# A change to a kernel

A Trainium2 kernel in raw Bass. Each change is traced through the code before it is run; then its result is given, and at the end why.

## The inputs

From the reference program:

~~~python
kernel_name = 'mk_seq_postln_d1_jaxref_r8_d1e1ea'
~~~

The reference program's inputs, by name, type and shape:

~~~text
L0_attn_x: float32 [2, 1024, 256]
L0_attn_wq_w: float32 [256, 256]
L0_attn_wq_b: float32 [256]
L0_attn_wk_w: float32 [64, 256]
L0_attn_wk_b: float32 [64]
L0_attn_wv_w: float32 [64, 256]
L0_attn_wv_b: float32 [64]
L0_attn_cp_w: float32 [256, 256]
L0_attn_cp_b: float32 [256]
L0_ffn_gate_w: float32 [16, 256]
L0_ffn_gate_b: float32 [16]
L0_ffn_w1_shared: float32 [256, 176]
L0_ffn_w2_shared: float32 [176, 256]
L0_ffn_w3_shared: float32 [256, 176]
L0_ffn_w1_routed: float32 [16, 256, 176]
L0_ffn_w2_routed: float32 [16, 176, 256]
L0_ffn_w3_routed: float32 [16, 256, 176]
~~~

## The kernel

This version passes the check below. Parts that the changes do not touch are left out, as marked.

~~~python
from contextlib import ExitStack
import concourse.bass as bass
import numpy as np
from concourse import mybir
F32 = mybir.dt.float32
F32R = mybir.dt.float32r
BF16 = mybir.dt.bfloat16
U16 = mybir.dt.uint16
U32 = mybir.dt.uint32
ALU = mybir.AluOpType
ACT = mybir.ActivationFunctionType
AX_X = mybir.AxisListType.X
P = 128
B, T, C = 2, 1024, 256
NH, G = 16, 4
NKV = NH // G
HD = C // NH
KVW = NKV * HD
KC = C // P
TT = T // P
HALF = 512
NHALF = T // HALF
TH = HALF // P
NE, HID, TOPK = 16, 176, 4
HALL = (NE + 1) * HID
NCH = -(-HALL // P)
NCR = NE * HID // P
LAST = HALL - (NCH - 1) * P
EPS = 1e-5
NEG = -1e30
I32 = mybir.dt.int32
GROUPS = B * T // HALF
PROBROWS = 3 * NE
PAIRS = ((0, 0), (0, 1), (0, 2), (1, 0), (1, 1), (2, 0))
ROWS = len(PAIRS) * HD
MROWS = 2
QROWS = ROWS + MROWS
NSLOT = 3
NPROB = 3
assert NHALF * NKV == TT
NREST = 4
WLOADS, WLOADS1, WLOADS2 = 7, 3, 4
NT = B * TT
NX = NE + 1
KA, KB, KB2 = P, HID - P, 64
REG = B * T + P
META = 3 * TOPK
ROW = C + META
NTILE = 2 * -(-(B * T * TOPK // P + NE) // 2)
NRP = NTILE // 2
NSHP = NT // 2
EARLY = NSHP - TH // 2
NPAIR = NRP + NSHP
FAR = B * T * TOPK
NXS, NYS, NSEL, AHEAD = 3, 2, 6, 3
HEADGROUPS = [(b, q, g) for b in range(B) for q in range(NHALF) for g in range(NKV)]
NK = len(HEADGROUPS)
def max_units(q):
    if q:
        return [(i, (h,), (i + 1) * P, 2 * HALF) for i in range(TH, TT) for h in range(G)]
    units = [(0, (0, 1, 2, 3), P, P), (1, (0, 1, 2, 3), 2 * P, 2 * P)]
    for i in (2, 3):
        units += [(i, (0, 1), (i + 1) * P, HALF), (i, (2, 3), (i + 1) * P, HALF)]
    return units
def exp_steps(q):
    return [(j, max(0, P * (j - TH * q)), j >= TH * q) for j in range(TH * (q + 1))]
def first_items(b):
    items = [("xT", b, k, 0) for k in range(KC)] + [("proj", b, 0, 0), ("proj", b, 1, 0)]
    items += [("xT", b, k, 1) for k in range(KC)]
    if b == 0:
        items = [("wT", 0), ("wT", 1)] + items + [("wT", 2)]
    return items + [("v", b), ("proj", b, 2, 0)]
def later_items(b):
    return [("proj", b, m, 1) for m in range(KC + 1)] + ([("wT", 3)] if b == 0 else [])
def rows_items(b, q):
    items = []
    for s in range(TH + 3):
        for lag, name in ((0, "yT"), (1, "cp"), (2, "ln"), (3, "x1T")):
            if 0 <= s - lag < TH:
                items.append((name, b, q * TH + s - lag))
    return items + [("gate", b, q), ("route", b, q), ("rank", b, q)]
S_KINDS = ("proj", "v", "smax", "mrow", "norm", "cp", "gate", "rank", "list")
T_KINDS = ("wT", "xT", "st", "yT", "x1T")
STEPS = [(k, n) for k, (_, q, _) in enumerate(HEADGROUPS) for n in range(len(exp_steps(q)))]
STEP_NO = {s: n for n, s in enumerate(STEPS)}
HOP = 0.2
LAND = 2.3
# ... lines 88 to 101 left out
    if kind in ("st", "pv"):
# ... lines 103 to 107 left out
def plan(pace=1.0, lead=4):
    seq, done = [], {}
    clock = {"pe": 8.0, "act": 8.0, "dve": 10.0, "sp": 8.0, "pool": 8.0}
    rings = {"T": [], "S": []}
    def ready(item):
        kind = item[0]
# ... lines 114 to 178 left out
        if kind in S_KINDS and len(rings["S"]) >= 2:
            at_ = max(at_, rings["S"][-2])
        if kind in T_KINDS and len(rings["T"]) >= 3:
# ... lines 182 to 187 left out
        kind = item[0]
        if kind in ("split", "evac"):
# ... lines 190 to 194 left out
        if kind in ("kload", "qload"):
# ... lines 196 to 198 left out
        kind = item[0]
# ... lines 200 to 208 left out
        if kind in T_KINDS:
            rings["T"].append(end + HOP)
        if kind in S_KINDS:
# ... lines 212 to 219 left out
        elif kind in ("kload", "qload"):
# ... lines 221 to 225 left out
        elif kind in ("ln", "gate"):
# ... lines 227 to 254 left out
    while any(streams):
        best = None
        for rank, stream in enumerate(streams):
# ... lines 258 to 268 left out
            key = (wait if wait > 0.05 else 0.0, rank)
            if best is None or key < best[0]:
                best = (key, stream)
        item = best[1].pop(0)
        put(item)
    return seq
def weight_units():
    first = [("wA", 3 * c, min(3 * c + 3, NX)) for c in range(6)]
    loads = {k: [first[k]] for k in range(6)}
    loads[8] = [("wU", 0), ("wU", 1)]
    loads[9] = [("wU", 2), ("wU", 3), ("wB", 0, 3)]
    loads[10] = [("wU", 4), ("wB", 3, 6), ("wB", 6, 9)]
    loads[11] = [("wU", 5), ("wB", 9, 12)]
    loads[12] = [("wU", 6), ("wB", 12, 15)]
    loads[13] = [("wU", 7), ("wU", 8), ("wB", 15, NX)]
    loads[14] = [("wU", 9)]
    return loads
def with_weights(seq):
    out, waiting, scatters, since = [], [], [], 0
    loads = weight_units()
    for item in seq:
# ... lines 290 to 297 left out
        if item[0] == "rank":
            scatters += [("scat",) + item[1:] + (n,) for n in range(TH * TOPK)]
            since = 0
        if scatters and since % 6 == 5:
            out.append(scatters.pop(0))
    return out + [("wsplit",) + u for u in waiting] + scatters
LASTU = [("wU", s) for s in range(10, NX)]
def rows_steps():
    b, q = B - 1, NHALF - 1
    steps = []
    for s in range(TH + 3):
        steps.append([(name, b, q * TH + s - lag) for lag, name in ((0, "yT"), (1, "cp"), (2, "ln"), (3, "x1T"))
                      if 0 <= s - lag < TH])
    steps += [[("gate", b, q)], [("route", b, q)], [("rank", b, q)], [("list",)]]
    return steps
SEQ = with_weights(plan())
STEPS_LATE = rows_steps()
LATE = [item for step in STEPS_LATE for item in step]
FIRST = [item for step in STEPS_LATE[:-3] for item in step]
SLOTS = {(-2, 1): STEPS_LATE[-3], (-1, 1): STEPS_LATE[-2], (0, 1): STEPS_LATE[-1]}
def late(i, second):
    return SLOTS.get((i, second), [])
def count(*kinds):
    return {item: n + 1 for n, item in enumerate(i for i in SEQ + LATE if i[0] in kinds)}
S_NO, T_NO = count(*S_KINDS), count(*T_KINDS)
BEFORE_LATE = {"S": sum(i[0] in S_KINDS for i in SEQ), "T": sum(i[0] in T_KINDS for i in SEQ)}
PV_NO, EVAC_NO = count("pv"), count("evac")
PROJ_NO, CP_NO, LN_NO = count("proj"), count("cp"), count("ln")
SEL_NO = {item: n + 1 for n, item in enumerate(
    i for i in SEQ if i[0] == "st" and i[3] == G - 1 and exp_steps(HEADGROUPS[i[1]][1])[i[2]][2])}
LASTCP, LASTRANK = ("cp", B - 1, TT - 1), ("rank", B - 1, NHALF - 1)
LAST_AT = {0: LASTU[0:2], 1: LASTU[2:4], 3: LASTU[4:6], 4: LASTU[6:]}
BASE, TOP = 16512, 229344
CONSTS = 15
QAT = (1, 2, 0)
BOUNDED = "counted on the chip from 16 experts and 80 tiles"
WORDER = [i[1:] for i in SEQ if i[0] == "wsplit"]
AORDER = [u for u in WORDER if u[0] != "wB"]
BORDER = [u for u in WORDER if u[0] == "wB"]
def attention_moe(nc, x, wq_w, wq_b, wk_w, wk_b, wv_w, wv_b, cp_w, cp_b, gate_w, gate_b,
                  w1_shared, w2_shared, w3_shared, w1_routed, w2_routed, w3_routed,
                  rot_q, rot_k, expert_of, iota_e, out):
    xs_dram = nc.dram_tensor("xs_scratch", (NX * REG, ROW), F32, kind="Internal").ap()
    y4_dram = nc.dram_tensor("y4_scratch", (FAR, C), F32, kind="Internal").ap()
    ctx = ExitStack()
    with ctx:
        def sem(name):
            return ctx.enter_context(nc.semaphore(name))
        def pb(name, shape, dt=F32, stack=ctx):
            return stack.enter_context(nc.psum_tensor(name, shape, dt))
        place = [BASE]
        def sb(name, shape, dt=F32):
            width = 2 if dt is BF16 else 4
            size = -(-int(np.prod(shape[1:])) * width // 32) * 32
            t = nc.alloc_sbuf_tensor_at(name, shape, dt, offset=place[0])
            place[0] += size
            assert place[0] <= TOP, name
            return t
        ident = sb("ident", [P, P])
# ... lines 357 to 360 left out
        eps_pow = sb("eps_pow", [P, TH])
        x1row = sb("x1row", [P, NT, ROW])
        padrow = sb("padrow", [P, ROW])
        cpb_b = sb("cpb_b", [P, C])
        gwT = sb("gwT", [P, KC, NE])
# ... lines 366 to 369 left out
        one16 = sb("one16", [P, NE])
        base = sb("base", [P, NE])
        jcol = sb("jcol", [P, 1])
        j128 = sb("j128", [P, 1])
# ... lines 374 to 377 left out
        idx = sb("idx", [P, TH, 8], U32)
        hit = sb("hit", [P, TH, TOPK, NE])
        pick = sb("pick", [P, TH, NE], BF16)
        tsum = sb("tsum", [P, TH, 1])
        trec = sb("trec", [P, TH, 1])
        slotf = sb("slotf", [P, TH, NE])
        slots = sb("slots", [P, TH, TOPK])
        slotu = sb("slotu", [P, GROUPS, TH, TOPK], U32)
        nt = sb("nt", [P, 4, NE])
        er = sb("er", [P, 4])
        rep = sb("rep", [P, 2, P])
        E_b = sb("E_b", [P, NTILE])
        EI = sb("EI", [1, NTILE], I32)
        RI = sb("RI", [1, NTILE], I32)
        BI = sb("BI", [1, NE], I32)
        MX = sb("MX", [P, G, TH])
        M2 = sb("M2", [P, MROWS, G * TH], BF16)
        MT = sb("MT", [MROWS * G * TH, P], BF16)
# ... lines 396 to 398 left out
        rs1 = sb("rs1", [P, 3, 1])
        eqs = sb("eqs", [P, NSEL, 2, TOPK])
        prs = sb("prs", [P, NSEL, 2, 2, TOPK])
        dst = sb("dst", [P, NSEL, 2], U32)
        st2 = sb("st2", [P, 2, 6])
        mv2 = sb("mv2", [P, NSHP, 2, 2])
        ve2 = sb("ve2", [P, NSHP, 2])
        rs2 = sb("rs2", [P, NSHP, 2])
        sh2 = sb("sh2", [P, NSHP, 2])
        work = place[0]
        xh = sb("xh", [P, 2, 2, KC, P], F32R)
# ... lines 410 to 419 left out
        assert work_end <= place[0]
        at_wA = place[0]
        wA = sb("wA", [P, NX, 2, C], F32R)
        weights = place[0]
        wB = sb("wB", [P, NX, C], F32R)
        wU = sb("wU", [P, NX, 2, KC, 2 * HID], F32R)
        place[0] = at_wA
        wA_raw = sb("wA_raw", [P, NX, 2, C])
        wB_raw = sb("wB_raw", [P, NX, C])
        wU_raw = sb("wU_raw", [P, NX, 2, KC, 2 * HID])
        weights_end = place[0]
        xs = sb("xs", [P, NXS, 2, ROW])
        ys = sb("ys", [P, NYS, 2, C])
        moe_end = place[0]
        place[0] = weights_end - NX * 2 * KC * 2 * HID * 4 + 2 * KC * 2 * HID * 4
        y4 = sb("y4", [P, NT, TOPK, C])
        assert place[0] <= weights_end
        place[0] = weights
        wq_n = sb("wq_n", [P, KC, C])
        wk_n = sb("wk_n", [KVW, C])
        wv_n = sb("wv_n", [KVW, C])
        cp_n = sb("cp_n", [P, KC, C])
        gw_n = sb("gw_n", [NE, C])
        rq = sb("rq", [P, KC, P])
        rk = sb("rk", [KVW, KVW])
        bq_n = sb("bq_n", [P, KC])
        bk_n = sb("bk_n", [KVW, 1])
        bv_b = sb("bv_b", [P, KVW])
        wqT = sb("wqT", [P, KC, C])
        wkT = sb("wkT", [P, KC, KVW])
        wvT = sb("wvT", [P, KC, KVW])
# ... lines 451 to 455 left out
        KS = [sb("KS0", [QROWS, NKV, T], BF16)]
        V = [sb("V0", [P, TT, NKV, 2 * HD])]
# ... lines 458 to 461 left out
        QS = sb("QS", [QROWS, NSLOT, 2 * G, HALF], BF16)
# ... lines 463 to 465 left out
        O = sb("O", [P, 2, HALF])
# ... lines 467 to 532 left out
        s_xh = sem("s_xh")
        s_xl = sem("s_xl")
        s_up = sem("s_up")
        s_h1 = sem("s_h1")
        s_z = sem("s_z")
        s_tanh = sem("s_tanh")
        s_g = sem("s_g")
        s_gT = sem("s_gT")
        s_gh = sem("s_gh")
        s_gl = sem("s_gl")
        s_down = sem("s_down")
        s_y0 = sem("s_y0")
        s_y1 = sem("s_y1")
        s_eq = sem("s_eq")
        s_sel = sem("s_sel")
        s_ysc = [sem(f"s_ysc{i}") for i in range(NYS)]
        s_y4 = [sem(f"s_y4_{i}") for i in range(NSHP)]
        s_shift = sem("s_shift")
        s_st2 = sem("s_st2")
        s_var2 = sem("s_var2")
        s_rstd2 = sem("s_rstd2")
        s_norm2 = sem("s_norm2")
        s_out = sem("s_out")
        block = ctx.enter_context(nc.Block())
        x1 = x1row[:, :, 0:C]
        ID, WT, DT = slice(C, C + TOPK), slice(C + TOPK, C + 2 * TOPK), slice(C + 2 * TOPK, ROW)
        def tile_of(b, i):
            return b * TT + i
        def shared(m):
            return m < EARLY or m >= EARLY + NRP
        def shared_pair(m):
            return m if m < EARLY else m - NRP
        def weight_part(u):
            kind = u[0]
            if kind == "wA":
                return [a[:, u[1]:u[2], n, :] for a, n in ((wA, 0), (wA, 1), (wA_raw, 1))]
            return [a[:, u[1], n, :, :] for a, n in ((wU, 0), (wU, 1), (wU_raw, 1))]
        def loads_of(u):
            return {"wA": 2 if u[1] == 0 else 1, "wB": 4 if u[1] == 0 else 2, "wU": 2}[u[0]]
        @block.sync
        def _(sp):
            def xload(b, half):
                t0 = b * T + half * HALF
                i0 = b * TT + half * TH
                sp.dma_start(x1[:, i0:i0 + TH, :],
                             x[t0:t0 + HALF, :].rearrange("(i p) c -> p i c", p=P)).then_inc(s_x[b][half], 16)
            sp.dma_start(wq_n[:, :, :], wq_w.rearrange("(m p) c -> p m c", p=P)).then_inc(s_wload, 16)
# ... lines 580 to 585 left out
            def keys_part(b, half, part):
                c = slice(half * HALF, (half + 1) * HALF)
                sp.wait_ge((s_part1, s_part2, s_part3)[part], PROJ_NO[("proj", b, 0, half)])
                if (part, half) == (0, 0):
                    sp.wait_ge(s_ones, b + 1)
                for a, pair in enumerate(PAIRS):
                    if pair[1] == part:
                        sp.dma_start(KS[b][a * HD:(a + 1) * HD, :, c], kp[:, part, c]).then_inc(s_kload[b][half], 16)
            def queries_part(s, part):
                b, q, g = HEADGROUPS[2 * s]
                m = g // 2
                sp.wait_ge((s_part1, s_part2, s_part3)[part], PROJ_NO[("proj", b, 1 + m, q)])
                for a, pair in enumerate(PAIRS):
                    if pair[0] == part:
                        sp.dma_start(QS[a * HD:(a + 1) * HD, QAT[s % NSLOT], :, :],
                                     qp[:, m, part, q * HALF:(q + 1) * HALF]).then_inc(s_qload[s % NSLOT], 16)
# ... lines 602 to 636 left out
            def run(item):
# ... lines 638 to 644 left out
                elif kind == "qload":
                    s = item[1]
                    if s >= NSLOT:
                        last = 2 * (s - NSLOT) + 1
                        sp.wait_ge(s_T, T_NO[("st", last, len(exp_steps(HEADGROUPS[last][1])) - 1, G - 1)])
                    if s:
                        for part in range(3):
                            queries_part(s, part)
                    if s == 0:
                        xload(1, 0)
                        xload(1, 1)
                    if s == 1:
                        sp.wait_ge(s_const, CONSTS)
                        sp.dma_start(xs_dram[NE * REG:NE * REG + NE * P, :].rearrange("(m p) c -> p m c", p=P),
                                     padrow[:, :].unsqueeze(1).to_broadcast([P, NE, ROW])).then_inc(s_pad, 16)
                elif kind == "mrow":
                    k = item[1]
                    sp.wait_ge(s_Sfree, S_NO[item])
                    g = HEADGROUPS[k][2]
                    sp.dma_start(QS[ROWS:QROWS, QAT[(k // 2) % NSLOT], g % 2 * G:(g % 2 + 1) * G, :]
                                 .rearrange("s h (i t) -> s (h i) t", t=P), MT[:, :]).then_inc(s_mrow, 16)
                elif kind == "wload":
                    freed(item[1:])
                    load_weights(item[1:])
            for item in SEQ:
                run(item)
            sp.wait_ge(s_pv, len(PV_NO))
            for u in LASTU[0:4]:
                load_weights(u)
            sp.wait_ge(s_S, S_NO[LASTCP])
            for u in LASTU[4:]:
                load_weights(u)
            sp.wait_ge(s_bi, 1)
            for e0 in range(0, NE, 4):
# ... lines 679 to 681 left out
                for row in rows:
                    sp.dma_start(xs_dram[bass.ds(row, P), :], padrow[:, :]).then_inc(s_pad, 16)
            sp.wait_ge(s_S, S_NO[("list",)])
            sp.wait_ge(s_Sfree, S_NO[("list",)])
            for h in range(GROUPS):
                sp.wait_ge(s_scat[h], 16 * TH * TOPK)
            sp.wait_ge(s_pad, 16 * NX)
            sp.wait_ge(s_wlob, len(BORDER))
            for n in range(NRP):
                if n % 2 == 0:
                    _, rows = nc.values_load_multi_w_load_instructions(
                        RI[0:1, 2 * n:2 * n + 4], engines=(mybir.EngineType.SP,), min_val=0, max_val=NX * REG - P,
                        skip_runtime_bounds_check_because=BOUNDED)
                if n >= NXS:
                    sp.wait_ge(s_xT, EARLY + n - NXS + 1)
                    sp.wait_ge(s_sel, n - NXS + 1)
                for t in range(2):
                    sp.dma_start(xs[:, n % NXS, t, :], xs_dram[bass.ds(rows[2 * (n % 2) + t], P), :]).then_inc(s_xs[n % NXS], 16)
            sp.wait_ge(s_up, EARLY + NRP)
            for i in range(NYS):
                sp.wait_ge(s_ysc[i], 32 * ((NRP - i + NYS - 1) // NYS))
            y4_rows = y4_dram.rearrange("(i p k) c -> p i (k c)", p=P, k=TOPK)
            for n in range(NSHP):
                sp.dma_start(y4[:, 2 * n:2 * n + 2, :, :].rearrange("p i k c -> p i (k c)"),
                             y4_rows[:, 2 * n:2 * n + 2, :]).then_inc(s_y4[n], 16)
            for n in range(NSHP):
                sp.wait_ge(s_norm2, 2 * (n + 1))
                sp.dma_start(out[2 * n * P:2 * (n + 1) * P, :].rearrange("(i p) c -> p i c", p=P),
                             x1[:, 2 * n:2 * n + 2, :]).then_inc(s_out, 16)
            sp.wait_ge(s_out, 16 * NSHP)
        @block.gpsimd
        def _(pool):
            chain = [0]
            def link(ins):
                chain[0] += 1
                ins.then_inc(s_pool, 1)
                pool.wait_ge(s_pool, chain[0])
            for m in (ident, ident_b, mask_b, padrow):
                nc.gpsimd.memset(m[:, :], 0.0).then_inc(s_const, 1)
            for m in (tri_b, ones_b):
                nc.gpsimd.memset(m[:, :], 1.0).then_inc(s_const, 1)
            pool.wait_ge(s_const, 6)
            for m in (ident, ident_b):
                nc.gpsimd.affine_select(out=m[:, :], in_=m[:, :], compare_op=ALU.not_equal, fill=1.0, base=0,
                                        pattern=[[-1, P]], channel_multiplier=1).then_inc(s_const, 1)
            nc.gpsimd.affine_select(out=mask_b[:, :], in_=mask_b[:, :], compare_op=ALU.is_ge, fill=NEG, base=0,
                                    pattern=[[-1, P]], channel_multiplier=1).then_inc(s_const, 1)
            nc.gpsimd.affine_select(out=tri_b[:, :], in_=tri_b[:, :], compare_op=ALU.is_ge, fill=0.0, base=-1,
                                    pattern=[[1, P]], channel_multiplier=-1).then_inc(s_const, 1)
            nc.gpsimd.memset(eps_pow[:, :], -0.5).then_inc(s_const, 1)
            nc.gpsimd.memset(padrow[:, ID], -1.0).then_inc(s_const, 1)
            pool.dma_start(cp_n[:, :, :], cp_w.rearrange("(m p) c -> p m c", p=P)).then_inc(s_wload2, 16)
            pool.dma_start(cpb_b[:, :], cp_b.partition_broadcast(P)).then_inc(s_wload2, 16)
            pool.dma_start(gb_b[:, :], gate_b.partition_broadcast(P)).then_inc(s_wload2, 16)
            pool.dma_start(iota_b[:, :], iota_e.partition_broadcast(P)).then_inc(s_wload2, 16)
            nc.gpsimd.iota(x1row[:, :, DT], pattern=[[P * TOPK, NT], [1, TOPK]], base=-FAR, channel_multiplier=TOPK,
                           allow_small_or_imprecise_dtypes=True).then_inc(s_const, 1)
            nc.gpsimd.iota(jcol[:, :], pattern=[[0, 1]], base=0, channel_multiplier=1,
                           allow_small_or_imprecise_dtypes=True).then_inc(s_const, 1)
            nc.gpsimd.iota(j128[:, :], pattern=[[0, 1]], base=0, channel_multiplier=P,
                           allow_small_or_imprecise_dtypes=True).then_inc(s_const, 1)
            def scatter_rows(b, q, n):
                h = b * NHALF + q
                i, k = divmod(n, TOPK)
                if n == 0:
                    pool.wait_ge(s_slot, h + 1)
                    pool.wait_ge(s_const, CONSTS)
                nc.gpsimd.indirect_dma_start(
                    xs_dram, bass.IndirectOffsetOnAxis(ap=slotu[:, h, i, k:k + 1], axis=0),
                    x1row[:, tile_of(b, q * TH + i), :], None, bounds_check=NX * REG - 1,
                    oob_is_err=False).then_inc(s_scat[h], 16)
            def run(item):
                kind = item[0]
                if kind == "split":
# ... lines 756 to 758 left out
                    part = (kp if m == 0 else qp[:, m - 1, :, :])[:, :, half * HALF:(half + 1) * HALF]
                    pool.wait_ge(s_part2, n + 1)
                    nc.gpsimd.tensor_tensor(part[:, 2, :], rest[0:rows, n % NREST, :], part[:, 1, :], ALU.subtract).then_inc(s_part3, 1)
                elif kind == "norm":
                    b, i = divmod(item[1], NHALF * NKV)
                    if item[1] == 0:
                        pool.wait_ge(s_wload2, 16 * WLOADS2)
                    if i == 0:
                        pool.wait_ge(s_T, T_NO[("xT", b, KC - 1, NHALF - 1)])
                    row = x1[:, tile_of(b, i), :]
                    nc.gpsimd.tensor_tensor(row, row, cpb_b[:, :], ALU.add).then_inc(s_res, 1)
                elif item in SEL_NO:
                    _, k, n, _ = item
                    pool.wait_ge(s_Tfree, T_NO[item])
                    blk = prob[:, (PV_NO[("pv", k, n)] - 1) % NPROB, :, 0:P]
                    nc.gpsimd.affine_select(out=blk, in_=blk, compare_op=ALU.is_ge, fill=0.0, base=0,
                                            pattern=[[0, G], [1, P]], channel_multiplier=-1).then_inc(s_diag, 1)
                elif kind == "cp":
                    n = CP_NO[item] - 1
                    pool.wait_ge(s_var, n + 1)
                    nc.gpsimd.tensor_tensor(rs1[:, n % 3, :], ve1[:, n % 3, :], eps_pow[:, 0:1], ALU.pow).then_inc(s_rstd, 1)
                elif kind == "wzero":
                    pool.wait_ge(s_part3, len(PROJ_NO))
                    pool.wait_ge(s_Sfree, max(S_NO[("v", B - 1)], S_NO[("proj", B - 1, KC, 1)]))
                    nc.gpsimd.memset(wB_raw[:, :, :], 0.0).then_inc(s_wzero, 1)
                elif kind == "wsplit":
                    u = item[1:]
                    if u[0] == "wB":
                        return
                    pool.wait_ge(s_whi, WORDER.index(u) + 1)
                    hi, lo, raw = weight_part(u)
                    nc.gpsimd.tensor_tensor(lo, raw, hi.bitcast(F32), ALU.subtract).then_inc(s_wlo, 1)
                elif kind == "scat":
                    scatter_rows(*item[1:])
                elif kind == "rank" and item in LATE:
                    for n in range(TH * TOPK):
                        scatter_rows(*item[1:], n)
            for item in SEQ:
                run(item)
            pool.wait_ge(s_pv, len(PV_NO))
            nc.gpsimd.memset(w_[:, :, :], 0.0).then_inc(s_gzero, 1)
            for item in LATE:
                run(item)
            def choose(n):
                j = n % NSEL
                pool.wait_ge(s_eq, n + 1)
                if n >= NSEL:
                    pool.wait_ge(s_y1, EARLY + n - NSEL + 1)
                    pool.wait_ge(s_y0, EARLY + n - NSEL + 1)
                link(nc.gpsimd.tensor_tensor(prs[:, j, :, :, :], xs[:, n % NXS, :, C + TOPK:ROW].rearrange("p t (a k) -> p t a k", a=2),
                                             eqs[:, j, :, :].unsqueeze(2).to_broadcast([P, 2, 2, TOPK]), ALU.mult))
                for k in (2, 1):
                    link(nc.gpsimd.tensor_tensor(prs[:, j, :, :, 0:k], prs[:, j, :, :, 0:k], prs[:, j, :, :, k:2 * k], ALU.add))
                nc.gpsimd.tensor_scalar(dst[:, j, :], prs[:, j, :, 1, 0], float(FAR), None, ALU.add).then_inc(s_sel, 1)
            def send(n):
                pool.wait_ge(s_sel, n + 1)
                for t, s in enumerate((s_y0, s_y1)):
                    pool.wait_ge(s, EARLY + n + 1)
                    nc.gpsimd.indirect_dma_start(
                        y4_dram, bass.IndirectOffsetOnAxis(ap=dst[:, n % NSEL, t:t + 1], axis=0),
                        ys[:, n % NYS, t, :], None, bounds_check=FAR - 1, oob_is_err=False).then_inc(s_ysc[n % NYS], 16)
            for n in range(AHEAD):
                choose(n)
            for n in range(NRP):
                if n + AHEAD < NRP:
                    choose(n + AHEAD)
                send(n)
            for n in range(NSHP):
                pool.wait_ge(s_var2, n + 1)
                nc.gpsimd.tensor_tensor(rs2[:, n, :], ve2[:, n, :], eps_pow[:, 0:2], ALU.pow).then_inc(s_rstd2, 1)
        @block.scalar
        def _(act):
            act.dma_start(wk_n[:, :], wk_w).then_inc(s_wload, 16)
            act.dma_start(rk[:, :], rot_k).then_inc(s_wload, 16)
            act.dma_start(bk_n[:, :], wk_b.rearrange("(p a) -> p a", a=1)).then_inc(s_wload, 16)
            act.dma_start(gw_n[:, :], gate_w).then_inc(s_wload1, 16)
# ... lines 835 to 924 left out
            def split_rows(m):
                act.wait_ge(s_xT, m + 1)
                if m >= 2:
                    act.wait_ge(s_up, m - 1)
                nc.scalar.copy(xh[:, m % 2, :, :, :], psX[:, :, :, :]).then_inc(s_xh, 1)
            def first_hidden(m):
                if m:
                    act.wait_ge(s_z, m)
                    act.wait_ge(s_tanh, m)
                act.wait_ge(s_up, m + 1)
                nc.scalar.copy(h1[:, :, :], psH[:, :, 0:HID]).then_inc(s_h1, 1)
            def tanh(m):
                if m:
                    act.wait_ge(s_g, m)
                if shared(m):
                    act.wait_ge(s_h1, m + 1)
                    src = h1
                else:
                    act.wait_ge(s_z, m + 1)
                    src = z
                nc.scalar.activation(t_[:, :, :], src[:, :, :], ACT.Tanh, scale=0.5).then_inc(s_tanh, 1)
            def split_gated(m):
                act.wait_ge(s_gT, m + 1)
                if m >= 2:
                    act.wait_ge(s_down, m - 1)
                nc.scalar.copy(gh[:, m % 2, :, :, :], psG[:, :, :, :]).then_inc(s_gh, 1)
            def scaled(m):
                if shared(m):
                    return
                n = m - EARLY
                act.wait_ge(s_down, m + 1)
                act.wait_ge(s_sel, n + 1)
                if n >= NYS:
                    act.wait_ge(s_ysc[n % NYS], 32 * (n // NYS))
                nc.scalar.activation(ys[:, n % NYS, 0, :], psY[:, 0, 0:C], ACT.Identity,
                                     scale=prs[:, n % NSEL, 0, 0, 0:1]).then_inc(s_y0, 1)
            act.wait_ge(s_pv, len(PV_NO))
            for item in FIRST:
                run(item)
            for i in range(-2, NPAIR + 2):
                if i - 2 >= 0:
                    scaled(i - 2)
                if i + 2 < NPAIR:
                    split_rows(i + 2)
                if 0 <= i + 1 < NPAIR:
                    first_hidden(i + 1)
                for item in late(i, 0):
                    run(item)
                if 0 <= i < NPAIR:
# ... lines 974 to 978 left out
                for u in LAST_AT.get(i, ()):
                    act.wait_ge(s_w[u], 32)
                    hi, lo, raw = weight_part(u)
                    nc.scalar.copy(hi, raw).then_inc(s_whi2, 1)
            for n in range(NSHP):
                act.wait_ge(s_shift, n + 1)
                for t in range(2):
                    row = x1[:, 2 * n + t, :]
                    nc.scalar.activation(row, row, ACT.Identity, scale=rs2[:, n, t:t + 1],
                                         bias=sh2[:, n, t:t + 1]).then_inc(s_norm2, 1)
        @block.vector
        def _(dve):
            chain = [0]
            def link(ins):
                chain[0] += 1
                ins.then_inc(s_dve, 1)
                dve.wait_ge(s_dve, chain[0])
# ... lines 996 to 999 left out
            dve.wait_ge(s_wload2, 16 * WLOADS2)
            nc.vector.tensor_scalar(m128[:, :], iota_b[:, :], float(P), None, ALU.mult)
            nc.vector.tensor_scalar(base[:, :], iota_b[:, :], float(REG), None, ALU.mult)
            nc.vector.tensor_scalar(regb[:, :], iota_b[:, :], float(REG), None, ALU.mult)
            link(nc.vector.tensor_scalar(gb_b[:, :], gb_b[:, :], 0.5, None, ALU.add))
            def run(item):
                kind = item[0]
# ... lines 1007 to 1011 left out
                if kind == "proj":
# ... lines 1013 to 1020 left out
                    nc.vector.scalar_tensor_tensor(out=rest[0:rows, n % NREST, :], in0=ps[0:rows, 0:HALF], scalar=bias,
                                                   in1=part[:, 0, :], op0=ALU.add, op1=ALU.subtract).then_inc(s_Sfree, 1)
                elif kind == "v":
                    b = item[1]
                    nc.vector.tensor_tensor(V[b][:, :, :, 0:HD], ps[:, 0:HALF].rearrange("p (i v d) -> p i v d", i=TT, v=NKV),
                                            bv_b[:, :].rearrange("p (v d) -> p v d", v=NKV).unsqueeze(1)
                                            .to_broadcast([P, TT, NKV, HD]), ALU.add).then_inc(s_Sfree, 1)
                elif kind == "smax":
                    _, k, n = item
# ... lines 1030 to 1034 left out
                    nc.vector.tensor_reduce(out=MX[:, heads[0]:heads[-1] + 1, i - TH * q], in_=src, op=ALU.max,
                                            axis=AX_X).then_inc(s_Sfree, 1)
                    if n == len(max_units(q)) - 1:
                        dve.wait_ge(s_Sfree, S_NO[item])
# ... lines 1039 to 1047 left out
                elif kind == "norm":
# ... lines 1049 to 1057 left out
                    nc.vector.tensor_tensor(y[q][:, :, g * KVW:(g + 1) * KVW].rearrange("p i (h d) -> p i h d", h=G),
                                            ps[:, :, :, 0:HD], rc4.to_broadcast([P, TH, G, HD]), ALU.mult).then_inc(s_Sfree, 1)
                elif kind == "cp":
                    _, b, i = item
# ... lines 1062 to 1064 left out
                    dve.wait_ge(s_res, b * TT + i + 1)
                    nc.vector.tensor_tensor(r[:, n % 3, :], ps[:, 0:C], x1[:, tile_of(b, i), :], ALU.add).then_inc(s_Sfree, 1)
                    dve.wait_ge(s_Sfree, S_NO[item])
                    link(nc.vector.bn_stats(st1[:, :], r[:, n % 3, :]))
                    link(nc.vector.bn_aggr(mv1[:, n % 3, :], st1[:, :]))
                    nc.vector.tensor_scalar(ve1[:, n % 3, :], mv1[:, n % 3, 1:2], EPS, None, ALU.add).then_inc(s_var, 1)
                elif kind == "ln":
                    _, b, i = item
# ... lines 1073 to 1078 left out
                elif kind == "route":
# ... lines 1080 to 1098 left out
                    with nc.allow_low_precision("0 or 1 and their sums below 2, exact in bf16"):
                        nc.vector.tensor_reduce(out=pick[:, :, :], in_=hit[:, :, :, :].rearrange("p i k e -> p i e k"),
                                                op=ALU.add, axis=AX_X).then_inc(s_pick, 1)
                    link(nc.vector.tensor_reduce(out=tsum[:, :, 0], in_=top[:, :, 0:TOPK], op=ALU.add, axis=AX_X))
                    link(nc.vector.reciprocal(trec[:, :, :], tsum[:, :, :]))
                    nc.vector.scalar_tensor_tensor(out=x1row[:, tiles, WT], in0=top[:, :, 0:TOPK], scalar=0.5,
                                                   in1=trec[:, :, :].to_broadcast([P, TH, TOPK]), op0=ALU.mult, op1=ALU.mult)
                elif kind == "rank":
                    _, b, q = item
                    h = b * NHALF + q
                    link(nc.vector.tensor_tensor(slotf[:, :, :], ps[:, 0:TH * NE].rearrange("p (i e) -> p i e", i=TH),
                                                 base[:, :].unsqueeze(1).to_broadcast([P, TH, NE]), ALU.add))
                    nc.vector.tensor_tensor(base[:, :], ps[:, TH * NE:TH * NE + NE], base[:, :], ALU.add).then_inc(s_Sfree, 1)
                    link(nc.vector.tensor_tensor(hit[:, :, :, :], hit[:, :, :, :],
                                                 slotf[:, :, :].unsqueeze(2).to_broadcast([P, TH, TOPK, NE]), ALU.mult))
# ... lines 1114 to 1124 left out
            def tile_list():
                dve.wait_ge(s_Sfree, S_NO[LASTRANK])
                nc.vector.tensor_copy(BI[:, :], base[0:1, :]).then_inc(s_bi, 1)
                link(nc.vector.tensor_tensor(slotf[:, 0, :], base[:, :], regb[:, :], ALU.subtract))
                many = hit[:, :, :, :].rearrange("p i k m -> p (i k) m")
                link(nc.vector.tensor_tensor(many, slotf[:, 0, :].unsqueeze(2).to_broadcast([P, NE, NE]),
                                             m128[:, :].unsqueeze(1).to_broadcast([P, NE, NE]), ALU.is_gt))
                link(nc.vector.tensor_reduce(out=nt[:, 0, :], in_=many, op=ALU.add, axis=AX_X))
                link(nc.vector.tensor_tensor_scan(nt[:, 1, :], one16[:, :], nt[:, 0, :], 0.0, ALU.mult, ALU.add))
                link(nc.vector.tensor_scalar(nt[:, 2, :], nt[:, 1, :], jcol[:, 0:1], None, ALU.is_le))
                nc.vector.tensor_reduce(out=er[:, 0:1], in_=nt[:, 2, :], op=ALU.add, axis=AX_X)
                link(nc.vector.tensor_tensor(nt[:, 3, :], nt[:, 2, :], nt[:, 0, :], ALU.mult))
                link(nc.vector.tensor_reduce(out=er[:, 1:2], in_=nt[:, 3, :], op=ALU.add, axis=AX_X))
                link(nc.vector.tensor_scalar(er[:, 2:3], er[:, 1:2], -float(P), j128[:, 0:1], ALU.mult, ALU.add))
                link(nc.vector.scalar_tensor_tensor(out=er[:, 3:4], in0=er[:, 0:1], scalar=float(REG), in1=er[:, 2:3],
                                                    op0=ALU.mult, op1=ALU.add))
                nc.vector.tensor_copy(rep[:, 0, :], er[:, 0:1].to_broadcast([P, P]))
                nc.vector.tensor_copy(rep[:, 1, :], er[:, 3:4].to_broadcast([P, P])).then_inc(s_rep, 1)
            def list_out():
                dve.wait_ge(s_S, S_NO[("list",)])
                nc.vector.tensor_copy(E_b[:, :], psR[:, 0:NTILE])
                nc.vector.tensor_scalar(EI[:, :], psR[0:1, 0:NTILE], float(NE - 1), 1.0, ALU.min, ALU.add)
                nc.vector.tensor_copy(RI[:, :], psR[0:1, P:P + NTILE]).then_inc(s_Sfree, 1)
            def run_late(item):
                if item[0] == "list":
                    list_out()
                else:
                    run(item)
            for item in SEQ:
                run(item)
            def low_rows(m):
                dve.wait_ge(s_xh, m + 1)
                nc.vector.tensor_tensor(xl[:, m % 2, :, :, :], psX[:, :, :, :], xh[:, m % 2, :, :, :].bitcast(F32),
                                        ALU.subtract).then_inc(s_xl, 1)
            def product(m):
                dve.wait_ge(s_h1, m + 1)
                if m:
                    dve.wait_ge(s_g, m)
                nc.vector.tensor_tensor(z[:, :, :], h1[:, :, :], psH[:, :, HID:2 * HID], ALU.mult).then_inc(s_z, 1)
            def gated(m):
# ... lines 1165 to 1170 left out
                nc.vector.scalar_tensor_tensor(out=w_[:, :, 0:KA], in0=t_[:, :, 0:KA], scalar=1.0, in1=z[:, :, 0:KA],
                                               op0=ALU.add, op1=ALU.mult)
                for n in range(2):
                    last = nc.vector.scalar_tensor_tensor(out=w_[:, :, KA + n * KB2:KA + n * KB2 + KB], in0=t_[:, :, KA:HID],
                                                          scalar=1.0, in1=z[:, :, KA:HID], op0=ALU.add, op1=ALU.mult)
                last.then_inc(s_g, 1)
            def low_gated(m):
                dve.wait_ge(s_gh, m + 1)
                nc.vector.tensor_tensor(gl[:, m % 2, :, :, :], psG[:, :, :, :], gh[:, m % 2, :, :, :].bitcast(F32),
                                        ALU.subtract).then_inc(s_gl, 1)
            def match(n):
                dve.wait_ge(s_xs[n % NXS], 32 * (n // NXS + 1))
                if n >= NSEL:
                    dve.wait_ge(s_sel, n - NSEL + 1)
                nc.vector.tensor_tensor(eqs[:, n % NSEL, :, :], xs[:, n % NXS, :, ID],
                                        E_b[:, 2 * n:2 * n + 2].unsqueeze(2).to_broadcast([P, 2, TOPK]),
                                        ALU.is_equal).then_inc(s_eq, 1)
            def scaled(m):
                dve.wait_ge(s_down, m + 1)
                if shared(m):
                    n = shared_pair(m)
                    if n == 0 or n >= EARLY:
                        for h in range(GROUPS - 1 if n == 0 else GROUPS):
                            dve.wait_ge(s_scat[h], 16 * TH * TOPK)
                    for t, s in enumerate((s_y0, s_y1)):
                        row = x1[:, 2 * n + t, :]
                        nc.vector.scalar_tensor_tensor(out=row, in0=psY[:, t, 0:C], scalar=0.5, in1=row,
                                                       op0=ALU.mult, op1=ALU.add).then_inc(s, 1)
                    return
                n = m - EARLY
                dve.wait_ge(s_sel, n + 1)
                if n >= NYS:
                    dve.wait_ge(s_ysc[n % NYS], 32 * (n // NYS))
                nc.vector.tensor_scalar(ys[:, n % NYS, 1, :], psY[:, 1, 0:C], prs[:, n % NSEL, 1, 0, 0:1], None,
                                        ALU.mult).then_inc(s_y1, 1)
            for item in FIRST:
                run_late(item)
            for i in range(-2, NPAIR + 2):
                if 0 <= i < NPAIR:
                    gated(i)
                if i - 2 >= 0:
                    scaled(i - 2)
                if i + 2 < NPAIR:
                    low_rows(i + 2)
                    if not shared(i + 2):
                        if i + 2 == EARLY:
                            dve.wait_ge(s_Sfree, S_NO[("list",)])
                        match(i + 2 - EARLY)
                if 0 <= i + 1 < NPAIR:
                    product(i + 1)
                for item in late(i, 0):
                    run_late(item)
                if 0 <= i < NPAIR:
                    low_gated(i)
                for item in late(i, 1):
                    run_late(item)
                for u in LAST_AT.get(i, ()):
                    hi, lo, raw = weight_part(u)
                    dve.wait_ge(s_whi2, LASTU.index(u) + 1)
                    nc.vector.tensor_tensor(lo, raw, hi.bitcast(F32), ALU.subtract).then_inc(s_wlo2, 1)
            def token_sums(n):
                i = slice(2 * n, 2 * n + 2)
                dve.wait_ge(s_y4[n], 16)
                link(nc.vector.tensor_tensor(y4[:, i, 0:2, :], y4[:, i, 0:2, :], y4[:, i, 2:4, :], ALU.add))
                link(nc.vector.tensor_tensor(y4[:, i, 0, :], y4[:, i, 0, :], y4[:, i, 1, :], ALU.add))
                link(nc.vector.tensor_tensor(x1[:, i, :], x1[:, i, :], y4[:, i, 0, :], ALU.add))
                for t in range(2):
                    last = nc.vector.bn_stats(st2[:, t, :], x1[:, 2 * n + t, :])
                link(last)
                for t in range(2):
                    last = nc.vector.bn_aggr(mv2[:, n, t, :], st2[:, t, :])
                link(last)
                nc.vector.tensor_scalar(ve2[:, n, :], mv2[:, n, :, 1], EPS, None, ALU.add).then_inc(s_var2, 1)
            def shifts(n):
                dve.wait_ge(s_rstd2, n + 1)
                nc.vector.scalar_tensor_tensor(out=sh2[:, n, :], in0=mv2[:, n, :, 0], scalar=-1.0, in1=rs2[:, n, :],
                                               op0=ALU.mult, op1=ALU.mult).then_inc(s_shift, 1)
            dve.wait_ge(s_y0, NPAIR)
            dve.wait_ge(s_y1, NPAIR)
            for n in range(NSHP):
                token_sums(n)
                if n:
                    shifts(n - 1)
            shifts(NSHP - 1)
        @block.tensor
        def _(pe):
# ... lines 1257 to 1429 left out
            def rows_back(m):
                if m:
                    pe.wait_ge(s_xl, m)
                if shared(m):
                    pe.wait_ge(s_x1, NT if m >= EARLY else 2 * EARLY)
                    n = shared_pair(m)
                    src = x1row[:, 2 * n:2 * n + 2, :]
# ... lines 1437 to 1444 left out
            def expert(m, t):
                return slice(0, 1) if shared(m) else bass.ds(experts[m][t], 1)
# ... lines 1447 to 1471 left out
            def gated_back(m):
                pe.wait_ge(s_g, m + 1)
                if m:
                    pe.wait_ge(s_gl, m)
                for t in range(2):
                    for n in range(2):
                        last = nc.tensor.transpose(psG[:, t, n, :], w_[:, t, n * P:(n + 1) * P], ident[:, :])
                last.then_inc(s_gT, 1)
# ... lines 1480 to 1506 left out
_INS = ['L0_attn_x', 'L0_attn_wq_w', 'L0_attn_wq_b', 'L0_attn_wk_w', 'L0_attn_wk_b', 'L0_attn_wv_w', 'L0_attn_wv_b',
# ... lines 1508 to 1512 left out
    def rotation(heads, per, scale):
        out = np.zeros((heads * HD, per * HD), np.float32)
        for h in range(heads):
            for i in range(half):
                c, s = scale * np.cos(h * theta[i]), scale * np.sin(h * theta[i])
                even, odd = h * HD + 2 * i, h * HD + 2 * i + 1
                to_even, to_odd = 2 * i * per + h % per, (2 * i + 1) * per + h % per
                out[even, to_even], out[odd, to_even] = c, -s
                out[odd, to_odd], out[even, to_odd] = c, s
        return out
# ... lines 1523 to 1526 left out
def kernel(**inputs):
# ... lines 1528 to 1533 left out
    for name, a in [(n, _np.ascontiguousarray(inputs[n])) for n in _INS] + shape_constants():
# ... lines 1535 to 1537 left out
        args.append(nc.dram_tensor(f"in_{name}_dram", a.shape, _mybir.dt.from_np(a.dtype), kind="ExternalInput").ap())
    args.append(nc.dram_tensor("out_0_dram", (B * T, C), _mybir.dt.float32, kind="ExternalOutput").ap())
# ... lines 1540 to 1543 left out
~~~

## The check

Each version is built for the chip and then run in the instruction-level simulator with its race detector on. The run must end, and the outputs must be finite and agree with the reference within bounds. A version can fail by a data race, a semaphore race, a deadlock, NaN or inf, wrong values, a read of memory that it has not written, or a refusal by the build. The simulator fills memory that was never written with NaN and refuses most reads of bytes that still belong to an earlier tile.

## Change 1, to the kernel above

~~~diff
--- before.py
+++ after.py
@@ -51,7 +51,7 @@
 NSHP = NT // 2
 EARLY = NSHP - TH // 2
 NPAIR = NRP + NSHP
-FAR = B * T * TOPK
+FAR = B * T
 NXS, NYS, NSEL, AHEAD = 3, 2, 6, 3
 HEADGROUPS = [(b, q, g) for b in range(B) for q in range(NHALF) for g in range(NKV)]
 NK = len(HEADGROUPS)
@@ -338,7 +338,7 @@
                   w1_shared, w2_shared, w3_shared, w1_routed, w2_routed, w3_routed,
                   rot_q, rot_k, expert_of, iota_e, out):
     xs_dram = nc.dram_tensor("xs_scratch", (NX * REG, ROW), F32, kind="Internal").ap()
-    y4_dram = nc.dram_tensor("y4_scratch", (FAR, C), F32, kind="Internal").ap()
+    ya_dram = [nc.dram_tensor(f"y_sums{t}", (FAR, C), F32, kind="Internal").ap() for t in range(2)]
     ctx = ExitStack()
     with ctx:
         def sem(name):
@@ -432,7 +432,7 @@
         ys = sb("ys", [P, NYS, 2, C])
         moe_end = place[0]
         place[0] = weights_end - NX * 2 * KC * 2 * HID * 4 + 2 * KC * 2 * HID * 4
-        y4 = sb("y4", [P, NT, TOPK, C])
+        y2 = sb("y2", [P, NT, 2, C])
         assert place[0] <= weights_end
         place[0] = weights
         wq_n = sb("wq_n", [P, KC, C])
@@ -545,8 +545,9 @@
         s_y1 = sem("s_y1")
         s_eq = sem("s_eq")
         s_sel = sem("s_sel")
-        s_ysc = [sem(f"s_ysc{i}") for i in range(NYS)]
-        s_y4 = [sem(f"s_y4_{i}") for i in range(NSHP)]
+        s_zero = sem("s_zero")
+        s_sum = [sem(f"s_sum{t}") for t in range(2)]
+        s_y2 = [sem(f"s_y2_{i}") for i in range(NSHP)]
         s_shift = sem("s_shift")
         s_st2 = sem("s_st2")
         s_var2 = sem("s_var2")
@@ -657,6 +658,9 @@
                         sp.wait_ge(s_const, CONSTS)
                         sp.dma_start(xs_dram[NE * REG:NE * REG + NE * P, :].rearrange("(m p) c -> p m c", p=P),
                                      padrow[:, :].unsqueeze(1).to_broadcast([P, NE, ROW])).then_inc(s_pad, 16)
+                        for t in range(2):
+                            sp.dma_start(ya_dram[t].rearrange("(i p) c -> p i c", p=P),
+                                         padrow[:, 0:C].unsqueeze(1).to_broadcast([P, NT, C])).then_inc(s_zero, 16)
                 elif kind == "mrow":
                     k = item[1]
                     sp.wait_ge(s_Sfree, S_NO[item])
@@ -698,12 +702,12 @@
                 for t in range(2):
                     sp.dma_start(xs[:, n % NXS, t, :], xs_dram[bass.ds(rows[2 * (n % 2) + t], P), :]).then_inc(s_xs[n % NXS], 16)
             sp.wait_ge(s_up, EARLY + NRP)
-            for i in range(NYS):
-                sp.wait_ge(s_ysc[i], 32 * ((NRP - i + NYS - 1) // NYS))
-            y4_rows = y4_dram.rearrange("(i p k) c -> p i (k c)", p=P, k=TOPK)
+            for t in range(2):
+                sp.wait_ge(s_sum[t], 16 * NRP)
             for n in range(NSHP):
-                sp.dma_start(y4[:, 2 * n:2 * n + 2, :, :].rearrange("p i k c -> p i (k c)"),
-                             y4_rows[:, 2 * n:2 * n + 2, :]).then_inc(s_y4[n], 16)
+                for t in range(2):
+                    sp.dma_start(y2[:, 2 * n:2 * n + 2, t, :],
+                                 ya_dram[t][2 * n * P:2 * (n + 1) * P, :].rearrange("(i p) c -> p i c", p=P)).then_inc(s_y2[n], 16)
             for n in range(NSHP):
                 sp.wait_ge(s_norm2, 2 * (n + 1))
                 sp.dma_start(out[2 * n * P:2 * (n + 1) * P, :].rearrange("(i p) c -> p i c", p=P),
@@ -734,7 +738,7 @@
             pool.dma_start(cpb_b[:, :], cp_b.partition_broadcast(P)).then_inc(s_wload2, 16)
             pool.dma_start(gb_b[:, :], gate_b.partition_broadcast(P)).then_inc(s_wload2, 16)
             pool.dma_start(iota_b[:, :], iota_e.partition_broadcast(P)).then_inc(s_wload2, 16)
-            nc.gpsimd.iota(x1row[:, :, DT], pattern=[[P * TOPK, NT], [1, TOPK]], base=-FAR, channel_multiplier=TOPK,
+            nc.gpsimd.iota(x1row[:, :, DT], pattern=[[P, NT], [0, TOPK]], base=-FAR, channel_multiplier=1,
                            allow_small_or_imprecise_dtypes=True).then_inc(s_const, 1)
             nc.gpsimd.iota(jcol[:, :], pattern=[[0, 1]], base=0, channel_multiplier=1,
                            allow_small_or_imprecise_dtypes=True).then_inc(s_const, 1)
@@ -814,9 +818,14 @@
                 pool.wait_ge(s_sel, n + 1)
                 for t, s in enumerate((s_y0, s_y1)):
                     pool.wait_ge(s, EARLY + n + 1)
+                    if n:
+                        pool.wait_ge(s_sum[t], 16 * n)
+                    else:
+                        pool.wait_ge(s_zero, 32)
                     nc.gpsimd.indirect_dma_start(
-                        y4_dram, bass.IndirectOffsetOnAxis(ap=dst[:, n % NSEL, t:t + 1], axis=0),
-                        ys[:, n % NYS, t, :], None, bounds_check=FAR - 1, oob_is_err=False).then_inc(s_ysc[n % NYS], 16)
+                        ya_dram[t], bass.IndirectOffsetOnAxis(ap=dst[:, n % NSEL, t:t + 1], axis=0),
+                        ys[:, n % NYS, t, :], None, bounds_check=FAR - 1, oob_is_err=False,
+                        compute_op=ALU.add).then_inc(s_sum[t], 16)
             for n in range(AHEAD):
                 choose(n)
             for n in range(NRP):
@@ -955,7 +964,7 @@
                 act.wait_ge(s_down, m + 1)
                 act.wait_ge(s_sel, n + 1)
                 if n >= NYS:
-                    act.wait_ge(s_ysc[n % NYS], 32 * (n // NYS))
+                    act.wait_ge(s_sum[0], 16 * (n - NYS + 1))
                 nc.scalar.activation(ys[:, n % NYS, 0, :], psY[:, 0, 0:C], ACT.Identity,
                                      scale=prs[:, n % NSEL, 0, 0, 0:1]).then_inc(s_y0, 1)
             act.wait_ge(s_pv, len(PV_NO))
@@ -1200,7 +1209,7 @@
                 n = m - EARLY
                 dve.wait_ge(s_sel, n + 1)
                 if n >= NYS:
-                    dve.wait_ge(s_ysc[n % NYS], 32 * (n // NYS))
+                    dve.wait_ge(s_sum[1], 16 * (n - NYS + 1))
                 nc.vector.tensor_scalar(ys[:, n % NYS, 1, :], psY[:, 1, 0:C], prs[:, n % NSEL, 1, 0, 0:1], None,
                                         ALU.mult).then_inc(s_y1, 1)
             for item in FIRST:
@@ -1230,10 +1239,9 @@
                     nc.vector.tensor_tensor(lo, raw, hi.bitcast(F32), ALU.subtract).then_inc(s_wlo2, 1)
             def token_sums(n):
                 i = slice(2 * n, 2 * n + 2)
-                dve.wait_ge(s_y4[n], 16)
-                link(nc.vector.tensor_tensor(y4[:, i, 0:2, :], y4[:, i, 0:2, :], y4[:, i, 2:4, :], ALU.add))
-                link(nc.vector.tensor_tensor(y4[:, i, 0, :], y4[:, i, 0, :], y4[:, i, 1, :], ALU.add))
-                link(nc.vector.tensor_tensor(x1[:, i, :], x1[:, i, :], y4[:, i, 0, :], ALU.add))
+                dve.wait_ge(s_y2[n], 32)
+                link(nc.vector.tensor_tensor(y2[:, i, 0, :], y2[:, i, 0, :], y2[:, i, 1, :], ALU.add))
+                link(nc.vector.tensor_tensor(x1[:, i, :], x1[:, i, :], y2[:, i, 0, :], ALU.add))
                 for t in range(2):
                     last = nc.vector.bn_stats(st2[:, t, :], x1[:, 2 * n + t, :])
                 link(last)
~~~

### Trace

1. Hunks in order.
- `FAR` falls from 8192 to 2048.
- `y4_dram` (8192, 256) becomes `ya_dram[0]` and `ya_dram[1]`, each (2048, 256) F32.
- `y4` [P, 16, 4, 256] becomes `y2` [P, 16, 2, 256] at the same address.
- `s_ysc` and `s_y4` go; `s_zero`, `s_sum[0..1]` and `s_y2[0..7]` come.
- In `qload` s == 1, SP adds two DMAs from `padrow[:, 0:C]` into `ya_dram[t]`.
- The SP tail waits on `s_sum` and loads `y2` by two DMAs per n.
- The `x1row[:, :, DT]` iota has a new pattern.
- `send` adds waits and `compute_op=ALU.add`.
- ACT and DVE `scaled` wait on `s_sum[0]` and `s_sum[1]`.
- `token_sums` adds two values instead of four.

2. Numbers: NT = 16, NTILE = 2*ceil((64+16)/2) = 80, NRP = 40, NSHP = 8, EARLY = 6, NPAIR = 48. NTILE is formed from `B * T * TOPK` rather than `FAR`, so the smaller `FAR` leaves the tile count at 80.

3. Does the row index name the right token? The iota gives 128*i + p - 2048 in all four DT columns. Tile 0, partition 0 gives -2048; tile 9, partition 5 gives -891; tile 15, partition 127 gives -1. `choose` multiplies by the match flags, folds four into one with k = 2 and 1, and adds `float(FAR)`. The results are 0, 1157 and 2047. `xload` and `out` both use "(i p) c -> p i c", so 128*i + p is the token. A token holds an expert once among its top four, so one flag is set and the equal DT values are not summed twice. All values are exact in fp32.

4. What of padding rows? `padrow[:, ID]` is -1.0 and its other columns 0.0; no flag matches, the product is 0 and dst is 2048. `bounds_check=FAR - 1` is 2047 with `oob_is_err=False`, so the row is dropped, as index 8192 was against 8191. The iota still makes one `s_const` increment: 6 + 4 + 2 + 3 = 15 = CONSTS.

5. Who writes the accumulators before the first add? SP's DMAs cover dst [128, 16, 256] from a broadcast of [128, 256], columns 0 to 255. The only nonzero columns of `padrow` are `ID`, 256 to 259, so the source is all zeros. `sp.wait_ge(s_const, CONSTS)` stands above them in the same branch and orders both memsets. Each DMA adds 16 to `s_zero`, and `pool.wait_ge(s_zero, 32)` at n = 0 needs both in full. A partial mix of the two cannot satisfy 32, so the first add finds zeros.

6. Can two adds meet in one row? The Trainium skill, "DMA: Bandwidth & Descriptors", says an accumulating DMA reads its destination and writes later with nothing holding the bytes, and that repeated indices in one DMA lose addends. Within one DMA the 128 rows are of one expert and hence distinct tokens; the repeated index 2048 is out of bounds. Between DMAs on one tensor: n = 1 waits `s_sum[t]` >= 16, n = 20 waits 320, n = 39 waits 624. Each needs the full count of all earlier ones. The t = 0 and t = 1 streams use different tensors, so their overlap touches no common byte.

7. Is accumulation legal here? The same page ties accumulation to the GpSimd software path. `nc.gpsimd.indirect_dma_start` is on that engine, with fp32 on both sides, so neither a cast nor a wrong queue arises.

8. Is `ys` reused too soon? Tile n overwrites the slot of n - 2. ACT waits `s_sum[0]` >= 16*(n - 1): n = 2 waits 16 (DMA 0 done), n = 20 waits 304 (DMAs 0..18), n = 39 waits 608 (0..37). DVE does the same on `s_sum[1]` for its half t = 1. Because `send` serialises each stream, 16*(n - 1) cannot be made up from parts of different DMAs. That also closes the question of a semaphore race.

9. Is `dst` overwritten under a DMA? `choose(n + 3)` writes slot (n + 3) % 6, last used by tile n - 3. Before it, `send(n - 1)` waited `s_sum[t]` >= 16*(n - 1) for both t, so DMAs 0..n - 2 are complete. The scale operands in `prs` keep the `s_y0` and `s_y1` waits in `choose`.

10. Could the stricter waits form a cycle? `send(n)` waits for DMA n - 1, already issued, and for `s_y0`, `s_y1` of tile n. `scaled` of tile n waits for DMA n - 2, issued earlier on Pool. `choose(n + 3)` waits eqs from `match(n + 3)`, which needs xs loads; SP's xs slot wait is `s_sel` >= n - NXS + 1, a pattern left as it was, and `match` precedes it in the DVE loop by four trips, without needing DMA n. `scaled(n)` comes after `match(n + 4)`, whose xs slot needs `s_sel` >= n + 2; that comes from `choose(n + 1)`, run before `send(n - 2)`. No added wait points forward. The zero DMAs wait on nothing new, so n = 0 starts too.

11. The tail: SP waits 16*40 = 640 on each `s_sum`, which is every add of both streams, and through them the zero fill. `y2` slices [128, 2, 256] match source rows 256n to 256n + 255 viewed as [128, 2, 256]; n = 7 ends at row 2048. `s_y2[n]` gets 32, and DVE waits 32, the full sum of its two DMAs.

12. Space for `y2`: 16*2*256*4 = 32768 bytes per partition, half of `y4`, from the same start past expert 0 of `wU`. `sp.wait_ge(s_up, EARLY + NRP)` remains, so routed up weights are finished, and expert 0 stays outside for the last shared tiles.

13. `token_sums` adds column 0 and column 1, then `x1`, each through `link`; operands are [128, 2, 256] in SBUF at partition 0. No printed line still names `y4`, `y4_dram` or `s_ysc`. Semaphores grow by 11 - 10 = 1; the hidden declarations prevent a total.

14. `run`, `rows_back` and other partly omitted code hold no printed conflict. The riskiest access is the read-modify-write on `ya_dram[t]`; `pool.wait_ge(s_sum[t], 16 * n)` closes it, with `s_zero` closing its first use. The forecast is a pass, with a small residue for builder behaviour in the accumulating scatter.

Verdict before the run: it passes the check (chance of passing: 88 in 100).

### Result

The version passed the check.

## Why change 1 passed

A near version failed with a data race:

~~~text
RaceCondition: Single-core race (core 0)
WRITE(y_sums0) without proper synchronization with prior op WRITE(y_sums0) that updates s_zero to 16, but this WRITE only waited on s_zero >= 0. Both are SDMA packets (numbered per (queue, engine) ring, over the whole run, in the order their producers registered them): prior is packets on HWDGE queue of SP (qSPDynamicHW) engines 0,1,2,3,4,5,6,7,8,9,10,11,12,13,14,15 (#21 on engine 0); current is packets on HWDGE queue of SP (qSPDynamicHW) engines 0,1,2,3,4,5,6,7,8,9,10,11,12,13,14,15 (#30 on engine 0): same ring (engine 0), but no packet from #21 up to (not including) #30 carries DMB or WB, an [cut]
[cut]
~~~

From that version to this one:

~~~diff
--- before.py
+++ after.py
@@ -659,7 +659,7 @@
                         sp.dma_start(xs_dram[NE * REG:NE * REG + NE * P, :].rearrange("(m p) c -> p m c", p=P),
                                      padrow[:, :].unsqueeze(1).to_broadcast([P, NE, ROW])).then_inc(s_pad, 16)
-                    for t in range(2):
-                        sp.dma_start(ya_dram[t].rearrange("(i p) c -> p i c", p=P),
-                                     padrow[:, 0:C].unsqueeze(1).to_broadcast([P, NT, C])).then_inc(s_zero, 16)
+                        for t in range(2):
+                            sp.dma_start(ya_dram[t].rearrange("(i p) c -> p i c", p=P),
+                                         padrow[:, 0:C].unsqueeze(1).to_broadcast([P, NT, C])).then_inc(s_zero, 16)
                 elif kind == "mrow":
                     k = item[1]
~~~

The easiest place to break is `ya_dram[t]`: it must be zeroed exactly once before the accumulating scatters. The code keeps both `sp.dma_start(ya_dram[t]...)` calls inside `if s == 1:`. They therefore run once per tensor, after `sp.wait_ge(s_const, CONSTS)`, and `pool.wait_ge(s_zero, 32)` needs both of them whole.

In the near version the loop stands one level out, so every `qload` repeats it. The message names two WRITEs of `y_sums0` on SP's queue. The prior one brings `s_zero` to 16, and the later one waited only on `s_zero >= 0`. Being on the same ring does not order them, which the DMA skill page also states: descriptors start in order, but their writes may finish otherwise. With repeats, 32 could also be reached while later fills are still outstanding.

The adds are kept apart by `pool.wait_ge(s_sum[t], 16 * n)`, which needs every earlier DMA of that stream in full. Within one DMA the in-range indices are distinct tokens, and padding gives 2048, which `bounds_check=FAR - 1` drops. This answers the skill page's rule that nothing holds the bytes between an accumulate's read and its write.

On a chip. No chip run of this version is shown, and a pass in the simulator leaves that open.

The trace in hindsight. The forecast was right. Steps 5 and 6 decided it: the fill sits "in the same branch" as `CONSTS`, and each add waits for all earlier ones. Step 5 did not spell out that the branch also limits the fill to a single run.

Step 10 has one false statement, "`scaled(n)` comes after `match(n + 4)`". In a DVE trip `scaled(i - 2)` precedes `match(i + 2 - EARLY)`, so the last match before it is n + 3. That match needs `s_sel` >= n + 1, from `choose(n)`, run before `send(n - 3)` for n of at least 3. The absence of a cycle stands.

Step 14 leaves left-out code unjudged. The pass settles the doubt about the accumulating scatter for the builder and the simulator only.

To carry over. When a scatter becomes an accumulate into DRAM, check that the zero fill is waited for in full and is not repeated without a wait between, reading the indentation of its branch, and that each add is ordered after the adds before it that may touch the same rows, here by waiting for their full count.
